# A change to a kernel

A Trainium2 kernel in raw Bass. Each change is traced through the code before it is run; then its result is given, and at the end why.

## The inputs

From the reference program:

~~~python
kernel_name = 'mk_vit_tower_d1_tok_img1024_r4_778d4a'
~~~

The reference program's inputs, by name, type and shape:

~~~text
x: float32 [128, 3, 96, 96]
L0_tok_pixel_masks: float32 [4, 1, 168, 168]
L0_tok_conv_w: float32 [256, 3, 14, 14]
L0_tok_class_emb: float32 [256]
L0_tok_la_ln_q_g: float32 [256]
L0_tok_la_ln_q_b: float32 [256]
L0_tok_la_wq: float32 [256, 256]
L0_tok_la_ln_kv_g: float32 [256]
L0_tok_la_ln_kv_b: float32 [256]
L0_tok_la_wkv: float32 [256, 512]
L0_tok_la_proj_w: float32 [256, 256]
L0_tok_la_proj_b: float32 [256]
L0_tok_ga_ln_q_g: float32 [256]
L0_tok_ga_ln_q_b: float32 [256]
L0_tok_ga_wq: float32 [256, 256]
L0_tok_ga_ln_kv_g: float32 [256]
L0_tok_ga_ln_kv_b: float32 [256]
L0_tok_ga_wkv: float32 [256, 512]
L0_tok_ga_proj_w: float32 [256, 256]
L0_tok_ga_proj_b: float32 [256]
L0_tok_mod_w: float32 [256, 256]
L0_tok_mod_b: float32 [256]
L0_attn_ln_g: float32 [256]
L0_attn_ln_b: float32 [256]
L0_attn_f_in_w: float32 [1024, 256]
L0_attn_f_conv_w: float32 [512, 4]
L0_attn_f_conv_b: float32 [512]
L0_attn_f_xproj_w: float32 [48, 512]
L0_attn_f_dt_w: float32 [512, 16]
L0_attn_f_dt_b: float32 [512]
L0_attn_f_A_log: float32 [512, 16]
L0_attn_f_D_skip: float32 [512]
L0_attn_f_out_w: float32 [256, 512]
L0_attn_b_in_w: float32 [1024, 256]
L0_attn_b_conv_w: float32 [512, 4]
L0_attn_b_conv_b: float32 [512]
L0_attn_b_xproj_w: float32 [48, 512]
L0_attn_b_dt_w: float32 [512, 16]
L0_attn_b_dt_b: float32 [512]
L0_attn_b_A_log: float32 [512, 16]
L0_attn_b_D_skip: float32 [512]
L0_attn_b_out_w: float32 [256, 512]
L0_ffn_gate_w: float32 [8, 256]
L0_ffn_expert_w: float32 [8, 256, 256]
~~~

## The kernel

This version passes the check below. Parts that the changes do not touch are left out, as marked.

~~~python
from contextlib import ExitStack
import concourse.bass as bass
from concourse import mybir
ALU = mybir.AluOpType
ACT = mybir.ActivationFunctionType
AX = mybir.AxisListType
F32 = mybir.dt.float32
BF16 = mybir.dt.bfloat16
B, C, H, DH = 128, 256, 8, 32
P = 128
CH = C // P
W4, K9 = 4, 9
# ... lines 13 to 18 left out
L, DI, NS, R = 5, 512, 16, 16
ST = L - 1
DC = DI // P
NX = R + 2 * NS
GB = P // NS
NG = B // GB
E8 = 8
# ... lines 26 to 37 left out
KS = 12 * GB
# ... lines 39 to 52 left out
def tower(nc, a, out):
    top = ExitStack()
    with top:
        def sb(name, shape, dt=F32, ctx=top):
            return ctx.enter_context(nc.sbuf_tensor(name, shape, dt))
        def sem(name):
            return top.enter_context(nc.semaphore(name))
        ps = top.enter_context(nc.psum_tensor("ps", [P, 8 * 512], F32))
        def bank(n, lo=0, hi=512, p=P):
            return ps[0:p, n * 512 + lo:n * 512 + hi]
# ... lines 63 to 66 left out
        inw = sb("inw", [P, 2, CH, 2 * DI])
        xpw = sb("xpw", [P, 2, DC, NX])
        dtw = sb("dtw", [33, 2, DI])
        expA = sb("expA", [P, 2, DI])
        gatew = sb("gatew", [P, CH, E8])
        hbuf = sb("hbuf", [P, L, C])
        maskb = sb("maskb", [P, GB, NS])
        selb = sb("selb", [KS, 2, P], BF16)
# ... lines 75 to 78 left out
        dparts = nc.dram_tensor("dparts", (NG, 6, GB, ST * DI), BF16, kind="Internal").ap()
        uparts = nc.dram_tensor("uparts", (NG, 6, GB, ST * DI), BF16, kind="Internal").ap()
        bparts = nc.dram_tensor("bparts", (NG, 12, GB, 2 * L * P), BF16, kind="Internal").ap()
        NY = 3 * 32 + GB
        yscr = nc.dram_tensor("yscr", (NG, 2, NY, DI), F32, kind="Internal").ap()
# ... lines 84 to 152 left out
        def halves(n):
            return ps[:, :].rearrange("p (a n) -> p a n", n=1024)[:, 0:CH, n * 512:n * 512 + P]
# ... lines 155 to 161 left out
        with nc.Block() as block:
            @block.sync
            def _(sp):
# ... lines 165 to 189 left out
                for d in range(2):
                    sp.dma_start(inw[:, d], a["in_wT"][d].rearrange("(h p) n -> p h n", p=P)).then_inc(s_late, 16)
                    sp.dma_start(xpw[:, d], a["xproj_wT"][d].rearrange("(c p) n -> p c n", p=P)).then_inc(s_late, 16)
                    for g in range(GB):
                        sp.dma_start(expA[g * NS:(g + 1) * NS, d], a["A_logT"][d]).then_inc(s_late, 16)
# ... lines 195 to 201 left out
            def _(pool):
# ... lines 203 to 210 left out
                for j in range(NG):
# ... lines 212 to 216 left out
                pool.tensor_copy(selb[:, :, :], sel[:, :, :]).then_inc(s_const, 1)
# ... lines 218 to 233 left out
            def _(pe):
# ... lines 235 to 301 left out
                def agg_turned(w):
# ... lines 303 to 305 left out
                    elif w < W4 - 1:
# ... lines 307 to 410 left out
                for t in range(L):
# ... lines 412 to 414 left out
                    for h in range(CH):
                        mm = pe.transpose(ps[:, h * 1024 + t * B:h * 1024 + (t + 1) * B], xn[:, t, h * P:(h + 1) * P],
# ... lines 417 to 419 left out
            def _(act):
# ... lines 421 to 425 left out
                act.sem_inc(emb_free, 2)
                act.sem_inc(kv_free, 2)
                act.sem_inc(red_kept, 2)
# ... lines 429 to 452 left out
                def exponential(w):
                    act.wait_ge(sc_ready, w + 1)
                    act.activation(ex[:, :, :], sc[:, :, :], ACT.Exp, scale=QSCALE).then_inc(ex_ready, 1)
# ... lines 456 to 468 left out
                embedded(1, [[lambda: copy_offset(2)], [], [lambda: exponential(0), lambda: copy_offset(3)]])
                keys_values(1)
                for w in (2, 3):
                    embedded(w, [[lambda: agg_copied(w - 2)], [], [lambda: exponential(w - 1)], [lambda: lo_copied(w - 2)],
# ... lines 473 to 477 left out
                exponential(3)
# ... lines 479 to 481 left out
                act.activation(expA[:, :, :], expA[:, :, :], ACT.Exp).then_inc(expA_ready, 1)
# ... lines 483 to 488 left out
                act.activation(gex[:, :, :], gsc[:, :, :], ACT.Exp, scale=QSCALE).then_inc(gex_ready, 1)
# ... lines 490 to 492 left out
            def _(dve):
                ch = Chain(dve, d_chain)
                dve.memset(onesc[:, :], 1.0 / C)
                dve.sem_inc(tr_free, 2)
                dve.sem_inc(kvs_free, 2)
                dve.sem_inc(q_free, 1)
                def gain(i):
# ... lines 500 to 502 left out
                    for h in range(CH):
                        dve.tensor_scalar(wall[:, h, o:o + n], wall[:, h, o:o + n], col(s + "_g", h), None,
                                          ALU.mult).then_inc(s_wg, 1)
# ... lines 506 to 513 left out
                def window_mean(w):
# ... lines 515 to 529 left out
                    dve.tensor_scalar(redw[:, q, :, :], redt[:, 0, :, :], 1.0 / K9, None,
                                      ALU.mult).then_inc(red_ready, 1)
# ... lines 532 to 535 left out
                def query(w):
# ... lines 537 to 539 left out
                    dve.scalar_tensor_tensor(out=qn[:, :], in0=bank(T_Q, 0, C), scalar=rstd[:, K9:K9 + 1],
                                             in1=brow[:, 0:C], op0=ALU.mult, op1=ALU.add).then_inc(q_free, 1)
                    dve.wait_ge(q_free, w + 2)
                def multiplied(w, lo_, hi_):
                    dve.wait_ge(kv_free, 2 + 9 * w + hi_)
                    return ch.mark(dve.tensor_tensor(prod[:, lo_:hi_, :], kvs[:, w % 2, lo_:hi_, 0:C],
                                                     qn[:, :].unsqueeze(1).to_broadcast([P, hi_ - lo_, C]), ALU.mult))
# ... lines 547 to 550 left out
                def attention_begin(w):
# ... lines 552 to 560 left out
                    m_q = ch.mark(dve.tensor_tensor(prod[:, K9 - 1, :], qn[:, :], brow[:, 512:512 + C], ALU.mult))
# ... lines 562 to 572 left out
                    for t in range(K9):
                        last = ch.mark(dve.bn_aggr(mv[:, t, :], st[:, t, :]))
                    m_2 = multiplied(w, 6, 9)
                    ch.upto(last)
                    dve.tensor_scalar(veps[:, 0:K9], mv[:, 0:K9, 1], EPS, None, ALU.add).then_inc(veps_ready, 1)
                    ch.upto(scored(w, 6, 9, m_2))
                def softmax(w):
                    rk = rstd[:, 0:K9].unsqueeze(2).to_broadcast([P, K9, H])
                    dve.wait_ge(rstd_ready, 2 * w + 2)
                    ch.link(dve.tensor_tensor(sc[:, :, :], sc[:, :, :], rk, ALU.mult))
# ... lines 583 to 587 left out
                def attention_end(w):
# ... lines 589 to 593 left out
                    ch.link(dve.tensor_tensor(ex[:, :, :], ex[:, :, :],
                                              sm[:, :].unsqueeze(1).to_broadcast([P, K9, H]), ALU.mult))
                    ch.link(dve.tensor_tensor(ex[:, :, :], ex[:, :, :], rk, ALU.mult))
                    dve.wait_ge(kv_free, 2 + 9 * w + 9)
                    if w == W4 - 1:
                        for lo_, hi_ in PARTS3:
                            dve.tensor_tensor(prod[:, lo_:hi_, :].rearrange("p k (h d) -> p (k h) d", h=H),
                                              kvs[:, q, lo_:hi_, C:2 * C].rearrange("p k (h d) -> p k h d", h=H),
                                              ex[:, lo_:hi_, :].unsqueeze(3).to_broadcast([P, hi_ - lo_, H, DH]),
                                              ALU.mult).then_inc(prod_ready, 1)
                        return
                    ch.link(dve.tensor_tensor(prod[:, :, :].rearrange("p k (h d) -> p (k h) d", h=H),
                                              kvs[:, q, :, C:2 * C].rearrange("p k (h d) -> p k h d", h=H),
                                              ex[:, :, :].unsqueeze(3).to_broadcast([P, K9, H, DH]), ALU.mult))
                    dve.sem_inc(kvs_free, 1)
# ... lines 609 to 624 left out
                def token_stats(lo_, hi_):
                    marks = [ch.mark(dve.bn_stats(xst[:, t, :], hbuf[:, t, :])) for t in range(lo_, hi_)]
                    for t, k in zip(range(lo_, hi_), marks):
                        ch.upto(k)
                        last = ch.mark(dve.bn_aggr(xmv[:, t, :], xst[:, t, :]))
                    ch.upto(last)
                    dve.tensor_scalar(xv[:, lo_:hi_], xmv[:, lo_:hi_, 1], 1.0 + EPS, EPS * EPS, ALU.mult,
                                      ALU.add).then_inc(xv_ready, 1)
                def token_normed(lo_, hi_, k):
                    dve.wait_ge(xr_ready, k)
                    for t in range(lo_, hi_):
                        dve.tensor_scalar(xn[:, t, :], hbuf[:, t, :], xmv[:, t, 0:1], xr[:, t:t + 1], ALU.subtract,
                                          ALU.mult).then_inc(xn_ready, 1)
# ... lines 638 to 666 left out
                ch.link(dve.scalar_tensor_tensor(out=gqn[:, :], in0=gqraw[:, :], scalar=grs[:, W4:W4 + 1],
                                                 in1=brow[:, C:2 * C], op0=ALU.mult, op1=ALU.add))
                def class_scores(lo_, hi_, keys):
                    ch.link(dve.tensor_tensor(prod[:, lo_:hi_, :], keys,
                                              gqn[:, :].unsqueeze(1).to_broadcast([P, hi_ - lo_, C]), ALU.mult))
# ... lines 672 to 674 left out
                m_b = ch.mark(dve.tensor_tensor(prod[:, K9 - 1, :], gqn[:, :], brow[:, 1024:1024 + C], ALU.mult))
# ... lines 676 to 688 left out
                def by_rstd(dst, src):
                    for w in range(W4):
                        ins = dve.tensor_scalar(dst[:, w, :], src[:, w, :], grs[:, W4 - 1 - w:W4 - w], None, ALU.mult)
# ... lines 692 to 701 left out
                ch.link(dve.tensor_tensor(gex[:, :, :], gex[:, :, :], gmx[:, :].unsqueeze(1).to_broadcast([P, W4, H]), ALU.mult))
                by_rstd(gex, gex)
                dve.wait_ge(gkv_copied, W4)
                for lo_, hi_ in ((0, 2), (2, W4)):
                    dve.tensor_tensor(prod[:, lo_:hi_, :].rearrange("p k (h d) -> p (k h) d", h=H),
                                      gkvs[:, lo_:hi_, C:2 * C].rearrange("p k (h d) -> p k h d", h=H),
                                      gex[:, lo_:hi_, :].unsqueeze(3).to_broadcast([P, hi_ - lo_, H, DH]),
                                      ALU.mult).then_inc(gag_ready, 1)
# ... lines 710 to 719 left out
        siluz = sb("siluz", [P, 2, L, DI])
        skip = sb("skip", [P, 2, L, DI])
        CT = sb("CT", [P, 2, L, B])
        NR = 3
        NZ = 7
        pre = ExitStack()
        du = sb("du", [P, 2, 2, DI], ctx=pre)
        res = sb("res", [P, 2, 2, DI], ctx=pre)
        pt = sb("pt", [P, NR, 3, 2, DI], BF16, ctx=pre)
        diagD = sb("diagD", [P, 2, DC, P], ctx=pre)
        xnT = sb("xnT", [P, CH, L * B], ctx=pre)
        bz = sb("bz", [P, L * P], BF16, ctx=pre)
        acc = sb("acc", [P, 2, L * B], ctx=pre)
        dbl = sb("dbl", [NX, 2, L * B], ctx=pre)
        dtT = sb("dtT", [33, 2, L * B], ctx=pre)
        bd = sb("bd", [P, L, GB, NS], ctx=pre)
        cd = sb("cd", [P, L, GB, NS], ctx=pre)
        bct = sb("bct", [P, 2, L, NX], ctx=pre)
        xcT = sb("xcT", [P, 2, DC, L * B], ctx=pre)
        ez = sb("ez", [P, NZ, DI], ctx=pre)
        rc = sb("rc", [P, NZ, DI], ctx=pre)
        bhi = sb("bhi", [P, 2, L * P], BF16, ctx=pre)
        bmi = sb("bmi", [P, 2, L * P], BF16, ctx=pre)
        blo = sb("blo", [P, 2, L * P], BF16, ctx=pre)
        cbp = sb("cbp", [P, 2, L, NS], ctx=pre)
# ... lines 745 to 751 stand in the diff
        drows = sb("drows", [KS, 2, ST * DI], BF16, ctx=scn)
        urows = sb("urows", [KS, 2, ST * DI], BF16, ctx=scn)
# ... lines 754 to 760 stand in the diff
        bz_ready = sem("bz_ready")
        diag_ready, xnT_copied, x_chain = sem("diag_ready"), sem("xnT_copied"), sem("x_chain")
        xi_ready, acc_begun, acc_ready, xc_ready = sem("xi_ready"), sem("acc_begun"), sem("acc_ready"), sem("xc_ready")
        z_ready, z_copied, dbl_ready, dbl_copied = sem("z_ready"), sem("z_copied"), sem("dbl_ready"), sem("dbl_copied")
        dtT_set, bc_ready, bct_ready = sem("dtT_set"), sem("bc_ready"), sem("bct_ready")
        cd_ready, cdT_ready, CT_ready = sem("cd_ready"), sem("cdT_ready"), sem("CT_ready")
        bd_ready, bhi_ready, bres_ready, bmi_ready = sem("bd_ready"), sem("bhi_ready"), sem("bres_ready"), sem("bmi_ready")
        blo_ready, b_stored = sem("blo_ready"), sem("b_stored")
        dp_ready, xt_ready, ab_done, ez_ready, ln_ready = sem("dp_ready"), sem("xt_ready"), sem("ab_done"), sem("ez_ready"), sem("ln_ready")
        one_ready, lost_ready = sem("one_ready"), sem("lost_ready")
        rc_ready, delta_ready, u_ready, skip_ready = sem("rc_ready"), sem("delta_ready"), sem("u_ready"), sem("skip_ready")
        hi_ready, res_ready, mid_ready, low_ready = sem("hi_ready"), sem("res_ready"), sem("mid_ready"), sem("low_ready")
        p_stored = [sem(f"p_stored{r}") for r in range(NR)]
        STEPS = [(0, 0), (0, 1), (0, 2), (1, 0), (1, 1), (0, 3), (1, 2), (1, 3), (0, 4), (1, 4)]
        ITEMS = [(d, k if d == 0 else L - 1 - k) for d, k in STEPS]
        NI = len(ITEMS)
        def step(n):
            return STEPS[n][1]
        def kinds(n):
            return (0 if step(n) >= 1 else 1), (2 if step(n) < ST else 1)
        def stores(n):
            lo_, hi_ = kinds(n)
            return 3 * (hi_ - lo_)
        def stored(r, n):
            return 16 * sum(stores(m) for m in range(r, n, NR))
        XI_SLOT = [0, 1, 2, 3, 0, 1, 3, 0]
        DP_BANK = [4, 5, 6, 7, 4, 5, 4, 5, 4, 5]
        Z_BANK = [3, 6, 7, 4, 5, 6, 7, 4, 5, 4]
        XP_SLOT, BC_SLOT, CD_SLOT = [2, 0], [1, 1], [1, 3]
        def wide(slot, lo=0, hi=1024, p=P):
            return ps[0:p, slot * 1024 + lo:slot * 1024 + hi]
        def prepare_tensor(pe):
            def xi(n):
                d, c = divmod(n, DC)
                for lo_, hi_ in ((0, 512), (512, L * B)):
                    for h in range(CH):
                        mm = pe.matmul(wide(XI_SLOT[n], lo_, hi_), inw[:, d, h, c * P:(c + 1) * P],
                                       xnT[:, h, lo_:hi_], start=(h == 0), stop=(h == CH - 1))
                mm.then_inc(xi_ready, 1)
            def z(n):
                d, t = ITEMS[n]
                for h in range(CH):
                    mm = pe.matmul(bank(Z_BANK[n]), xnT[:, h, t * B:(t + 1) * B], inw[:, d, h, DI:2 * DI],
# ... lines 804 to 823 left out
            def xt(n):
# ... lines 825 to 829 left out
                for c in range(DC):
                    mm = pe.matmul(wide(n % 2, DI + c * P, DI + (c + 1) * P), xcT[:, d, c, t * B:(t + 1) * B],
# ... lines 832 to 910 left out
        def prepare_scalar(act):
            act.wait_ge(xnT_ready, 1)
            act.activation(xnT[:, 0, :], ps[:, 0:L * B], ACT.Identity,
                           scale=col("ln_g", 0), bias=col("ln_b", 0)).then_inc(xnT_copied, 1)
            def conv_begin(n):
# ... lines 916 to 919 left out
                act.activation(acc[:, n % 2, :], wide(XI_SLOT[n], 0, L * B), ACT.Identity,
                               scale=col(f"cw{d}", 4 * c + 3), bias=col(f"cb{d}", c)).then_inc(acc_begun, 1)
# ... lines 922 to 951 left out
            def softplus_terms(n):
                absolute(n)
                act.wait_ge(ab_done, n + 1)
                act.activation(ez[:, n % NZ, :], ez[:, n % NZ, :], ACT.Exp, scale=-1.0).then_inc(ez_ready, 1)
# ... lines 956 to 1046 left out
        def prepare_gpsimd(pool):
# ... lines 1048 to 1052 left out
            for d in range(2):
                pool.tensor_tensor(diagD[:, d, :, :], ident[:, :].unsqueeze(1).to_broadcast([P, DC, P]),
                                   col(f"D{d}", 0, DC).unsqueeze(2).to_broadcast([P, DC, P]), ALU.mult).then_inc(diag_ready, 1)
            mask4 = maskb[:, :, :].unsqueeze(1).to_broadcast([P, L, GB, NS])
            flat = bd[:, :, :, :].rearrange("p t g n -> p (t g n)")
            def b_spread(d):
                pool.wait_ge(bct_ready, d + 1)
                if d == 1:
                    pool.wait_ge(blo_ready, 1)
                pool.tensor_tensor(bd[:, :, :, :], bct[:, d, :, R:R + NS].unsqueeze(2).to_broadcast([P, L, GB, NS]),
                                   mask4, ALU.mult).then_inc(bd_ready, 1)
            def c_spread(d):
                pool.wait_ge(bct_ready, d + 1)
                if d == 1:
                    pool.wait_ge(cdT_ready, 1)
                pool.tensor_tensor(cd[:, :, :, :], bct[:, d, :, R + NS:NX].unsqueeze(2).to_broadcast([P, L, GB, NS]),
                                   mask4, ALU.mult).then_inc(cd_ready, 1)
            def b_rest(d):
                pool.wait_ge(bhi_ready, d + 1)
                pool.wait_ge(bd_ready, d + 1)
                pool.tensor_tensor(flat, flat, bhi[:, d, :], ALU.subtract).then_inc(bres_ready, 1)
            def b_low(d):
                pool.wait_ge(bmi_ready, d + 1)
                pool.wait_ge(bres_ready, d + 1)
                pool.tensor_tensor(blo[:, d, :], flat, bmi[:, d, :], ALU.subtract).then_inc(blo_ready, 1)
            b_spread(0)
            c_spread(0)
            b_rest(0)
            b_low(0)
            c_spread(1)
            b_spread(1)
            b_rest(1)
# ... lines 1085 to 1091 stand in the diff
                              ALU.mult, ALU.add).then_inc(xnT_copied, 1)
            for n in range(2 * DC):
                d, c = divmod(n, DC)
                dve.wait_ge(acc_begun, n + 1)
                for back in range(1, 4):
                    m = (L - back) * B
                    o = back * B
                    at = 1024 * XI_SLOT[n] + (0 if d == 0 else o)
                    dst = acc[:, n % 2, (o if d == 0 else 0):(o if d == 0 else 0) + m]
                    ins = dve.scalar_tensor_tensor(out=dst, in0=ps[:, at:at + m], scalar=col(f"cw{d}", 4 * c + 3 - back),
                                                   in1=dst, op0=ALU.mult, op1=ALU.add)
                    if back < 3:
                        ch.link(ins)
                    else:
                        ins.then_inc(acc_ready, 1)
            def c_dot_b(d):
                dve.wait_ge(bct_ready, d + 1)
                ch.link(dve.tensor_tensor(cbp[:, d, :, :], bct[:, d, :, R:R + NS], bct[:, d, :, R + NS:NX], ALU.mult))
                return ch.mark(dve.tensor_reduce(cb[:, d, :], cbp[:, d, :, :], AX.X, ALU.add))
            def lost(n):
                dve.wait_ge(one_ready, n + 1)
                dve.scalar_tensor_tensor(out=rc[:, n % NZ, :], in0=rc[:, n % NZ, :], scalar=-1.0, in1=ez[:, n % NZ, :],
                                         op0=ALU.add, op1=ALU.subtract).then_inc(lost_ready, 1)
            def above(n):
                dve.wait_ge(lost_ready, n + 1)
                dve.scalar_tensor_tensor(out=rc[:, n % NZ, :], in0=bank(DP_BANK[n]), scalar=0.0, in1=rc[:, n % NZ, :],
# ... lines 1118 to 1126 left out
            def u_(n):
# ... lines 1128 to 1132 left out
                dve.tensor_tensor(du[:, q, 1, :], du[:, q, 0, :], wide(n % 2, 0, DI), ALU.mult).then_inc(u_ready, 1)
# ... lines 1134 to 1141 left out
            def skip_(n):
                d, t = ITEMS[n]
                dve.wait_ge(u_ready, n + 1)
                dve.scalar_tensor_tensor(out=skip[:, d, t, :], in0=du[:, n % 2, 1, :], scalar=cb[:, d, t:t + 1],
                                         in1=wide(n % 2, DI, 2 * DI), op0=ALU.mult, op1=ALU.add).then_inc(skip_ready, 1)
# ... lines 1147 to 1169 left out
                if more:
                    lost(n + 5)
                skip_(n)
                if more:
                    above(n + 5)
                low(n)
                if n == 4:
                    delta_(5)
                    u_(5)
        w_landed, sum_done, gated_done = sem("w_landed"), sem("sum_done"), sem("gated_done")
        y_landed = [sem(f"y_landed{t}") for t in range(L)]
        ORDER = [2, 0, 4, 1, 3]
        NIL = ((0, 0), (L - 1, 1))
        def y_sum(eng, d, t):
            if (t, d) not in NIL:
                eng.wait_ge(y_landed[t], 32 if t in (0, L - 1) else 64)
                eng.tensor_tensor(skip[:, d, t, :], skip[:, d, t, :], ytok[:, d, t, :], ALU.add).then_inc(sum_done, 1)
        d_landed = [sem(f"d_landed{q}") for q in range(2)]
        u_landed = [sem(f"u_landed{q}") for q in range(2)]
        e_ready, e_free, da_ready = sem("e_ready"), sem("e_free"), sem("da_ready")
        bu_ready, bu_used = sem("bu_ready"), sem("bu_used")
        m2_done, m3_done, m4_done = sem("m2_done"), sem("m3_done"), sem("m4_done")
        s3_ready, h3_copied = sem("s3_ready"), sem("h3_copied")
        c_staged, padded, y_zeroed = sem("c_staged"), sem("padded"), sem("y_zeroed")
        y_done = [sem(f"y_done{k}") for k in range(2)]
        y_copied = [sem(f"y_copied{k}") for k in range(2)]
# ... lines 1196 to 1203 stand in the diff
            if not isinstance(n, int) or n > 0:
                eng.wait_ge(s_, n)
        def token(s_, d):
            return s_ if d == 0 else L - 1 - s_
        def pairs(eng, body):
            body(0, True, False)
            with eng.Fori(1, NPAIR - 1) as i:
                body(i, False, False)
            body(NPAIR - 1, False, True)
        def load_delta(sp, g, q, lo_, hi_):
            sp.dma_start(drows[KS // 2:KS, q, lo_ * DI:hi_ * DI],
                         dparts[bass.ds(g, 1), :, :, lo_ * DI:hi_ * DI].rearrange("g k i n -> (g k i) n")).then_inc(d_landed[q], 16)
        def load_u(sp, g, q, lo_, hi_):
            for k, n in ((0, 6), (6, 4), (10, 2)):
                sp.dma_start(urows[k * GB:(k + n) * GB, q, lo_ * DI:hi_ * DI],
                             uparts[bass.ds(g, 1), 0:n, :, lo_ * DI:hi_ * DI].rearrange("g k i n -> (g k i) n")).then_inc(u_landed[q], 16)
        def load_b(sp, g, q):
            sp.dma_start(brows[:, q], bparts[bass.ds(g, 1)].rearrange("g k i n -> (g k i) n")).then_inc(u_landed[q], 16)
        def load_rows(sp, g, q):
            load_delta(sp, g, q, 0, ST)
            load_u(sp, g, q, 0, ST)
            load_b(sp, g, q)
        def prepare_sync(sp):
            def store_b(d):
                sp.wait_ge(blo_ready, d + 1)
                for k, src in enumerate([bhi, bhi, bhi, bmi, bmi, blo]):
                    sp.dma_start(bparts[:, 2 * k + d, :, d * L * P:(d + 1) * L * P], src[:, d, :]).then_inc(b_stored, 16)
            def store(n):
                d, r = ITEMS[n][0], n % NR
                lo_, hi_ = kinds(n)
                sp.wait_ge(low_ready, n + 1)
                for kind in range(lo_, hi_):
                    o = (step(n) - 1 + kind) * DI
                    for k in range(3):
                        sp.dma_start((dparts, uparts)[kind][:, 2 * k + d, :, o:o + DI],
                                     pt[:, r, k, kind]).then_inc(p_stored[r], 16)
            sp.wait_ge(bz_ready, 1)
            for d in range(2):
                for k in range(6):
                    sp.dma_start(bparts[:, 2 * k + d, :, (1 - d) * L * P:(2 - d) * L * P], bz[:, :]).then_inc(b_stored, 16)
            store_b(0)
            for n in range(5):
                store(n)
            store_b(1)
            for n in range(5, 8):
                store(n)
            sp.wait_ge(b_stored, 16 * 24)
            sp.wait_ge(p_stored[0], stored(0, 7))
            sp.wait_ge(p_stored[2], stored(2, 7))
            sp.wait_ge(xc_ready, 2 * DC)
            sp.wait_ge(bc_ready, 2)
            sp.wait_ge(dp_ready, NI)
            sp.wait_ge(cdT_ready, 2)
            load_delta(sp, 0, 0, 0, 2)
            load_u(sp, 0, 0, 0, 3)
            load_b(sp, 0, 0)
# ... lines 1260 to 1265 left out
            load_delta(sp, 0, 0, 2, ST)
            load_u(sp, 0, 0, 3, ST)
            load_delta(sp, 1, 1, 0, ST)
            load_u(sp, 1, 1, 0, ST)
            load_b(sp, 1, 1)
        def scan_sync(sp):
            def store_y(g, k):
                sp.wait_ge(y_copied[k], g + 1)
                sp.dma_start(yscr[bass.ds(g, 1), k], yst[0:NY, k, :]).then_inc(y_stored[k], 16)
            def gather_y(k):
                sp.wait_ge(y_stored[k], 16 * (NG - 1))
                for j in range(4):
                    d, s_ = j % 2, 2 * k + 1 + j // 2
                    t = token(s_, d)
                    sp.dma_start(ytok[0:(NG - 1) * GB, d, t, :],
                                 yscr[0:NG - 1, k, 32 * j:32 * j + GB, :]).then_inc(y_landed[t], 16)
            def last_y(k):
                sp.wait_ge(y_copied[k], NG)
                for j in (2, 3, 0, 1):
                    d, s_ = j % 2, 2 * k + 1 + j // 2
                    t = token(s_, d)
                    sp.dma_start(ytok[(NG - 1) * GB:B, d, t, :],
                                 yst[32 * j:32 * j + GB, k, :]).then_inc(y_landed[t], 16)
            def load_outw(k):
                sp.dma_start(outw[:, :, :, :].rearrange("p d c n -> p (d c) n")[:, bass.ds(k, 1), :],
                             a["out_wT"].rearrange("d (c p) n -> p (d c) n", p=P)[:, bass.ds(k, 1), :]).then_inc(w_landed, 16)
            def load_expw(k):
                sp.dma_start(expw[:, :, bass.ds(k * C, C)],
                             a["expert_wT"].rearrange("(h p) n -> p h n", p=P)[:, :, bass.ds(k * C, C)]).then_inc(w_landed, 16)
            def body(i, first, last):
                if not first and not last:
                    load_expw(i - 1)
                    load_outw(i - 1)
                if last:
                    for k in (E8 - 2, E8 - 1):
                        load_expw(k)
                        load_outw(k)
# ... lines 1303 to 1309 stand in the diff
                    else:
                        store_y(g, 0)
                    if last and q == 0:
                        gather_y(0)
                    if not (first and q == 0):
                        store_y(g - 1, 1)
                    if last and q == 1:
                        gather_y(1)
            pairs(sp, body)
# ... lines 1319 to 1329 stand in the diff
                if j < 6:
                    pe.wait_ge(bu_used, 6 * g + j + 1)
                    b_ = 2 + j % 2
                else:
                    need(pe, h3_copied, 2 * g + j - 7)
                    b_ = j - 2
                mm = pe.matmul(bank(b_), brows[:, q, o * P:(o + 1) * P], urows[:, q, v:v + DI],
                               start=True, stop=(j < 6), skip_group_check=True)
                if j < 6:
                    mm.then_inc(bu_ready, 1)
            def add_decayed(g, q, d):
                pe.wait_ge(m3_done, 2 * g + d + 1)
                pe.matmul(bank(4 + d), ident[:, :], gb_at(q, 4 + d), start=False, stop=True,
                          skip_group_check=True).then_inc(s3_ready, 1)
            def outputs(g, q, k):
                need(pe, y_copied[k], g)
                if isinstance(g, int) and g == 0:
                    pe.wait_ge(y_zeroed, 1)
                if k == 0:
                    pe.wait_ge(c_staged, g + 1)
                    pe.wait_ge(bu_used, 2 + 6 * g + 2)
                    pe.wait_ge(m2_done, 2 * g + 2)
                else:
                    pe.wait_ge(m4_done, 2 * g + 2)
                for j in range(4):
                    d, s_ = j % 2, 2 * k + 1 + j // 2
                    mm = pe.matmul(ps[32 * j:32 * j + GB, (6 + k) * 512:(7 + k) * 512], cst[:, q, d, token(s_, d), :],
                                   gb_at(q, 4 * k + j), start=True, stop=True)
                mm.then_inc(y_done[k], 1)
# ... lines 1359 to 1422 stand in the diff
                act.activation(yst[0:NY, k, :], bank(6 + k, p=NY), ACT.Copy).then_inc(y_copied[k], 1)
            def stage_c(g, q):
                need(act, y_done[1], g - 1)
                act.activation(cst[:, q, :, :, :].rearrange("p d t b -> p (d t) b"),
                               CT[:, :, :, bass.ds(g * GB, GB)].rearrange("p d t b -> p (d t) b"),
                               ACT.Copy).then_inc(c_staged, 1)
            def copy_state(g, d):
# ... lines 1430 to 1456 stand in the diff
        def scan_gpsimd(pool):
            pool.wait_ge(xc_ready, 2 * DC)
            pool.wait_ge(bc_ready, 2)
            for q in range(2):
# ... lines 1461 to 1467 stand in the diff
                    pool.wait_ge(bu_used, 2 + 6 * g + j + 1)
                if s_ == 2:
                    need(pool, y_done[0], g)
                elif s_ == 3:
# ... lines 1472 to 1478 stand in the diff
                    g = 2 * i + q
                    for d in range(2):
                        decayed(g, q, 2, d)
                    if not (first and q == 0):
                        for d in range(2):
                            decayed(g - 1, 1 - q, 4, d)
                    for d in range(2):
                        decayed(g, q, 3, d)
            pairs(pool, body)
        def scan_vector(dve):
            dve.wait_ge(z_copied, 7)
# ... lines 1490 to 1506 stand in the diff
                dve.tensor_tensor(gb[:, d, :], da[:, d, :], bank(2 + d), ALU.mult).then_inc(bu_used, 1)
            def state(g, q, s_, d):
                j = 2 * s_ + d
                dve.wait_ge(bu_ready, 6 * g + j + 1)
                if s_ == 1:
                    need(dve, m2_done, 2 * g + d - 1)
                    dve.wait_ge(bu_used, 2 + 6 * g + d + 1)
                else:
                    dve.wait_ge(m2_done, 2 * g + d + 1)
# ... lines 1516 to 1552 stand in the diff
            for d in range(2):
                dve.tensor_tensor(skip[:, d, ORDER[0], :], skip[:, d, ORDER[0], :], siluz[:, d, ORDER[0], :],
                                  ALU.mult).then_inc(gated_done, 1)
        with nc.Block() as block:
            @block.tensor
            def _(pe):
                prepare_tensor(pe)
                scan_tensor(pe)
            @block.scalar
            def _(act):
                prepare_scalar(act)
                scan_scalar(act)
            @block.gpsimd
            def _(pool):
                prepare_gpsimd(pool)
                scan_gpsimd(pool)
            @block.vector
            def _(dve):
                prepare_vector(dve)
                scan_vector(dve)
            @block.sync
            def _(sp):
                prepare_sync(sp)
                scan_sync(sp)
        scn.close()
        fin = ExitStack()
# ... lines 1579 to 1587 left out
        eid = sb("eid", [P, E8], ctx=fin)
        gsco = sb("gsco", [P, L, E8], ctx=fin)
        gtop = sb("gtop", [P, L, E8], ctx=fin)
        gidx = sb("gidx", [P, L, E8], mybir.dt.uint32, ctx=fin)
        gidf = sb("gidf", [P, L], ctx=fin)
        hot = sb("hot", [P, L, E8], ctx=fin)
# ... lines 1594 to 1599 left out
        with nc.Block() as block:
# ... lines 1601 to 1621 left out
            def _(pe):
# ... lines 1623 to 1646 left out
                def experts(n):
                    pe.wait_ge(xt5_copied, n + 1)
                    for h in range(CH):
                        mm = pe.matmul(bank(7, C, C + E8), xfT[:, n % 2, h, :], gatew[:, h, :],
                                       start=(h == 0), stop=(h == CH - 1))
                    mm.then_inc(gate_ready, 1)
                    for k in range(E8 // 2):
# ... lines 1654 to 1656 left out
                        for h in range(CH):
                            mm = pe.matmul(bank(4 + m % 3), xfT[:, n % 2, h, :], expw[:, h, k * 512:(k + 1) * 512],
# ... lines 1659 to 1697 left out
            def _(dve):
                ch = Chain(dve, f_chain)
                for e in range(E8):
# ... lines 1701 to 1703 left out
                def gated(n):
                    t = ORDER[n]
                    for d in range(2):
# ... lines 1707 to 1709 left out
                        dve.tensor_tensor(skip[:, d, t, :], skip[:, d, t, :], siluz[:, d, t, :], ALU.mult).then_inc(gated_done, 1)
                def mixed(n):
                    dve.wait_ge(o_ready, n + 1)
                    dve.scalar_tensor_tensor(out=h1[:, n, :], in0=bank(2 + n % 2, 0, C), scalar=0.5, in1=hbuf[:, ORDER[n], :],
                                             op0=ALU.mult, op1=ALU.add).then_inc(h1_ready, 1)
# ... lines 1715 to 1719 left out
                    dve.tensor_scalar(xf[:, n, :], h1[:, n, :], fmv[:, n, 0:1], frs[:, n:n + 1], ALU.subtract,
                                      ALU.mult).then_inc(xf_ready, 1)
                    dve.wait_ge(xf_ready, n + 1)
                    ch.link(dve.tensor_tensor(mo[:, n, :], h1[:, n, :], xf[:, n, :], ALU.add))
                def chosen(n):
                    dve.wait_ge(gate_ready, n + 1)
                    dve.tensor_copy(gsco[:, n, :], bank(7, C, C + E8)).then_inc(gate_read, 1)
# ... lines 1727 to 1731 left out
                    for k in range(E8 // 2):
                        m = 4 * n + k
                        dve.wait_ge(ex5_ready, m + 1)
                        for e in range(2):
                            ins = dve.scalar_tensor_tensor(out=mo[:, n, :], in0=bank(4 + m % 3, e * C, (e + 1) * C),
                                                           scalar=hot[:, n, 2 * k + e:2 * k + e + 1], in1=mo[:, n, :],
                                                           op0=ALU.mult, op1=ALU.add)
# ... lines 1739 to 1743 left out
                    dve.sem_inc(mo_ready, 1)
# ... lines 1745 to 1755 left out
def lay_out(x):
# ... lines 1757 to 1780 left out
    arrays = {
# ... lines 1782 to 1786 left out
        "gate_wT": g["L0_ffn_gate_w"].T, "expert_wT": g["L0_ffn_expert_w"].transpose(2, 0, 1).reshape(C, E8 * C),
# ... lines 1788 to 1801 left out
~~~

## The check

Each version is built for the chip and then run in the instruction-level simulator with its race detector on. The run must end, and the outputs must be finite and agree with the reference within bounds. A version can fail by a data race, a semaphore race, a deadlock, NaN or inf, wrong values, a read of memory that it has not written, or a refusal by the build. The simulator fills memory that was never written with NaN and refuses most reads of bytes that still belong to an earlier tile.

## Change 1, to the kernel above

~~~diff
--- before.py
+++ after.py
@@ -745,7 +745,7 @@
         cb = sb("cb", [P, 2, L], ctx=pre)
         pre.close()
         outw = sb("outw", [P, 2, DC, C])
-        expw = sb("expw", [P, CH, E8 * C])
+        expw = inw[:, :, :, :].rearrange("p d h n -> p d (h n)")
         ytok = sb("ytok", [P, 2, L, DI])
         scn = ExitStack()
         margin = sb("margin", [P, 64], ctx=scn)
@@ -754,7 +754,7 @@
         brows = sb("brows", [KS, 2, 2 * L * P], BF16, ctx=scn)
         cst = sb("cst", [P, 2, 2, L, GB], ctx=scn)
         margin2 = sb("margin2", [P, 64], ctx=scn)
-        da = sb("da", [P, 10, DI], ctx=scn)
+        da = sb("da", [P, 14, DI], ctx=scn)
         gb = sb("gb", [P, 10, DI], ctx=scn)
         hb = sb("hb", [P, 3, 2, DI], ctx=scn)
         yst = sb("yst", [P, 2, DI], ctx=scn)
@@ -1085,7 +1085,7 @@
             b_low(1)
         def prepare_vector(dve):
             ch = Chain(dve, x_chain)
-            dve.sem_inc(e_free, 2)
+            dve.sem_inc(e_free, 1)
             dve.sem_inc(bu_used, 2)
             dve.wait_ge(xnT_ready, 1)
             dve.tensor_scalar(xnT[:, 1, :], ps[:, 1024:1024 + L * B], col("ln_g", 1), col("ln_b", 1),
@@ -1196,8 +1196,9 @@
         y_stored = [sem(f"y_stored{k}") for k in range(2)]
         NPAIR = NG // 2
         W_ALL = 16 * 2 * E8
-        def da_at(q, j):
-            return da[:, j + (2 if j >= 6 and q == 1 else 0), :]
+        def da_at(q, j, n=1):
+            at = j + (6 if j >= 2 and q == 1 else 0)
+            return da[:, at:at + n, :]
         def gb_at(q, j):
             return gb[:, j + (4 if j in (4, 5) and q == 1 else 0), :]
         def need(eng, s_, n):
@@ -1303,7 +1304,7 @@
                 for q in range(2):
                     g = 2 * i + q
                     if not last:
-                        sp.wait_ge(e_ready, 8 * g + 8)
+                        sp.wait_ge(e_ready, 4 * g + 4)
                         load_rows(sp, g + 2, q)
                     if last and q == 1:
                         last_y(0)
@@ -1319,11 +1320,11 @@
             last_y(1)
             sp.wait_ge(w_landed, W_ALL)
         def scan_tensor(pe):
-            def spread_delta(g, q, j):
-                o = (j // 2) * DI
-                pe.wait_ge(e_free, 8 * g + j + 1)
-                pe.matmul(bank(j % 2), selb[:, j % 2, :], drows[:, q, o:o + DI],
-                          start=True, stop=True).then_inc(e_ready, 1)
+            def spread_pair(g, q, s_):
+                pe.wait_ge(e_free, 4 * g + s_ + 1)
+                for d in range(2):
+                    mm = pe.matmul(bank(d), selb[:, d, :], drows[:, q, s_ * DI:(s_ + 1) * DI], start=True, stop=True)
+                mm.then_inc(e_ready, 1)
             def b_times_u(g, q, j):
                 o = (j % 2) * L + token(j // 2, j % 2)
                 v = (j // 2) * DI
@@ -1359,64 +1360,62 @@
             pe.wait_ge(padded, 2)
             pe.wait_ge(d_landed[0], 16)
             pe.wait_ge(skip_ready, NI - 1)
-            for j in range(4):
-                spread_delta(0, 0, j)
+            for s_ in range(2):
+                spread_pair(0, 0, s_)
             pe.wait_ge(u_landed[0], 16 * 4)
             pe.wait_ge(skip_ready, NI)
-            for j in range(4):
+            for j in range(2):
                 b_times_u(0, 0, j)
             pe.wait_ge(d_landed[0], 16 * 2)
-            for j in range(4, 6):
-                spread_delta(0, 0, j)
+            spread_pair(0, 0, 2)
+            for j in range(2, 4):
+                b_times_u(0, 0, j)
+            spread_pair(0, 0, 3)
             def body(i, first, last):
                 for q in range(2):
                     g = 2 * i + q
                     after = not (last and q == 1)
+                    if after:
+                        pe.wait_ge(d_landed[1 - q], 16 * (i + q) + (16 if q == 0 else 32))
+                        spread_pair(g + 1, 1 - q, 0)
                     b_times_u(g, q, 4)
+                    b_times_u(g, q, 5)
                     if not (first and q == 0):
                         add_decayed(g - 1, 1 - q, 1)
-                    b_times_u(g, q, 5)
-                    spread_delta(g, q, 6)
+                    if after:
+                        spread_pair(g + 1, 1 - q, 1)
                     if first and q == 0:
                         pe.wait_ge(z_copied, NI)
                         pe.wait_ge(u_landed[0], 16 * 7)
                     b_times_u(g, q, 6)
                     b_times_u(g, q, 7)
-                    spread_delta(g, q, 7)
-                    if after:
-                        pe.wait_ge(d_landed[1 - q], 16 * (i + q) + (16 if q == 0 else 32))
-                        spread_delta(g + 1, 1 - q, 0)
                     outputs(g, q, 0)
                     if after:
                         pe.wait_ge(u_landed[1 - q], 64 * (i + q) + (64 if q == 0 else 112))
                         b_times_u(g + 1, 1 - q, 0)
-                        spread_delta(g + 1, 1 - q, 1)
                         b_times_u(g + 1, 1 - q, 1)
-                        spread_delta(g + 1, 1 - q, 2)
-                        spread_delta(g + 1, 1 - q, 3)
+                        spread_pair(g + 1, 1 - q, 2)
                     if not (first and q == 0):
                         outputs(g - 1, 1 - q, 1)
                     if after:
-                        spread_delta(g + 1, 1 - q, 4)
                         b_times_u(g + 1, 1 - q, 2)
                         b_times_u(g + 1, 1 - q, 3)
+                        spread_pair(g + 1, 1 - q, 3)
                     add_decayed(g, q, 0)
-                    if after:
-                        spread_delta(g + 1, 1 - q, 5)
             def keep_clock(n):
                 for _ in range(n):
                     pe.matmul(bank(0), ident[:, :], expw[:, 0, 0:512], start=True, stop=True)
             pairs(pe, body)
             add_decayed(NG - 1, 1, 1)
             pe.wait_ge(w_landed, W_ALL)
-            pe.wait_ge(e_free, 2 + 8 * NG)
+            pe.wait_ge(e_free, 1 + 4 * NG)
             keep_clock(6)
             outputs(NG - 1, 1, 1)
             keep_clock(3)
         def scan_scalar(act):
-            def exponential(g, q, j):
-                act.wait_ge(e_free, 2 + 8 * g + j + 1)
-                act.activation(da_at(q, j), da_at(q, j), ACT.Exp, scale=-1.0).then_inc(da_ready, 1)
+            def exponentials(g, q, s_):
+                act.wait_ge(e_free, 1 + 4 * g + s_ + 1)
+                act.activation(da_at(q, 2 * s_, 2), da_at(q, 2 * s_, 2), ACT.Exp, scale=-1.0).then_inc(da_ready, 1)
             def copy_y(g, k):
                 act.wait_ge(y_done[k], g + 1)
                 act.wait_ge(y_stored[k], 16 * g)
@@ -1430,27 +1429,26 @@
                 act.wait_ge(s3_ready, 2 * g + d + 1)
                 need(act, m4_done, 2 * g + d - 1)
                 act.activation(hb[:, 2, d, :], bank(4 + d), ACT.Copy).then_inc(h3_copied, 1)
-            for j in range(4):
-                exponential(0, 0, j)
+            for s_ in range(4):
+                exponentials(0, 0, s_)
             def body(i, first, last):
                 for q in range(2):
                     g = 2 * i + q
                     after = not (last and q == 1)
+                    if after:
+                        exponentials(g + 1, 1 - q, 0)
                     if not (first and q == 0):
                         copy_state(g - 1, 1)
-                    exponential(g, q, 4)
-                    exponential(g, q, 5)
                     stage_c(g, q)
-                    exponential(g, q, 6)
-                    exponential(g, q, 7)
+                    if after:
+                        exponentials(g + 1, 1 - q, 1)
                     copy_y(g, 0)
                     if after:
-                        for j in range(3):
-                            exponential(g + 1, 1 - q, j)
+                        exponentials(g + 1, 1 - q, 2)
                     if not (first and q == 0):
                         copy_y(g - 1, 1)
                     if after:
-                        exponential(g + 1, 1 - q, 3)
+                        exponentials(g + 1, 1 - q, 3)
                         copy_state(g, 0)
             pairs(act, body)
             copy_y(NG - 1, 1)
@@ -1461,7 +1459,7 @@
                 pool.memset(drows[0:KS // 2, q, :], 0.0).then_inc(padded, 1)
             def decayed(g, q, s_, d):
                 j = 2 * (s_ - 1) + d
-                pool.wait_ge(da_ready, 8 * g + j + 1)
+                pool.wait_ge(da_ready, 4 * g + s_)
                 if s_ == 4:
                     pool.wait_ge(h3_copied, 2 * g + d + 1)
                 else:
@@ -1472,7 +1470,7 @@
                     need(pool, y_done[1], g - 1)
                 else:
                     need(pool, y_done[1], g)
-                pool.tensor_tensor(gb_at(q, j), da_at(q, j), hb[:, s_ - 2, d, :],
+                pool.tensor_tensor(gb_at(q, j), da_at(q, j)[:, 0, :], hb[:, s_ - 2, d, :],
                                    ALU.mult).then_inc({2: m2_done, 3: m3_done, 4: m4_done}[s_], 1)
             def body(i, first, last):
                 for q in range(2):
@@ -1490,17 +1488,16 @@
             dve.memset(ps[:, 6 * 512:8 * 512], 0.0).then_inc(y_zeroed, 1)
             dve.wait_ge(delta_ready, NI)
             dve.wait_ge(skip_ready, NI)
-            def argument(g, q, j):
-                dve.wait_ge(e_ready, 8 * g + j + 1)
-                if j in (2, 3):
-                    need(dve, m2_done, 2 * g + j - 3)
-                elif j in (4, 5):
-                    need(dve, m3_done, 2 * g + j - 5)
-                elif j >= 6:
-                    need(dve, m4_done, 2 * g + j - 9)
-                dve.tensor_tensor(da_at(q, j), bank(j % 2), expA[:, j % 2, :], ALU.mult).then_inc(e_free, 1)
+            def arguments(g, q, s_):
+                dve.wait_ge(e_ready, 4 * g + s_ + 1)
+                if s_ == 0:
+                    need(dve, bu_used, 2 + 6 * g - 4 if isinstance(g, int) and g == 0 else 6 * g - 2)
+                else:
+                    need(dve, (m2_done, m3_done, m4_done)[s_ - 1], 2 * g - 2)
+                dve.tensor_tensor(da_at(q, 2 * s_, 2), ps[:, 0:1024].rearrange("p (d n) -> p d n", d=2), expA[:, :, :],
+                                  ALU.mult).then_inc(e_free, 1)
             def decayed_1(g, q, d):
-                dve.wait_ge(da_ready, 8 * g + d + 1)
+                dve.wait_ge(da_ready, 4 * g + 1)
                 if d == 0:
                     need(dve, y_done[0], g)
                 dve.wait_ge(bu_ready, 6 * g + d + 1)
@@ -1516,37 +1513,36 @@
                     need(dve, m3_done, 2 * g + d - 1)
                 dve.tensor_tensor(hb[:, s_ - 1, d, :], gb[:, 2 * (s_ - 1) + d, :], bank(2 + d),
                                   ALU.add).then_inc(bu_used, 1)
-            for j in range(3):
-                argument(0, 0, j)
+            for s_ in range(3):
+                arguments(0, 0, s_)
             decayed_1(0, 0, 0)
             decayed_1(0, 0, 1)
-            argument(0, 0, 3)
+            arguments(0, 0, 3)
             for d in range(2):
                 state(0, 0, 1, d)
             def body(i, first, last):
                 for q in range(2):
                     g = 2 * i + q
                     after = not (last and q == 1)
-                    argument(g, q, 4)
-                    argument(g, q, 5)
-                    argument(g, q, 6)
+                    if after:
+                        arguments(g + 1, 1 - q, 0)
                     state(g, q, 2, 0)
-                    argument(g, q, 7)
+                    if after:
+                        arguments(g + 1, 1 - q, 1)
                     state(g, q, 2, 1)
                     if after:
-                        for j in range(3):
-                            argument(g + 1, 1 - q, j)
-                        for d in range(2):
-                            decayed_1(g + 1, 1 - q, d)
-                        argument(g + 1, 1 - q, 3)
+                        arguments(g + 1, 1 - q, 2)
+                        decayed_1(g + 1, 1 - q, 0)
+                        decayed_1(g + 1, 1 - q, 1)
+                        arguments(g + 1, 1 - q, 3)
                         for d in range(2):
                             state(g + 1, 1 - q, 1, d)
             pairs(dve, body)
             for d in range(2):
                 dve.wait_ge(s3_ready, 2 * (NG - 1) + d + 1)
-                dve.wait_ge(da_ready, 8 * (NG - 1) + 6 + d + 1)
+                dve.wait_ge(da_ready, 4 * NG)
                 dve.wait_ge(y_done[1], NG - 1)
-                dve.tensor_tensor(gb_at(1, 6 + d), da_at(1, 6 + d), bank(4 + d), ALU.mult).then_inc(m4_done, 1)
+                dve.tensor_tensor(gb_at(1, 6 + d), da_at(1, 6 + d)[:, 0, :], bank(4 + d), ALU.mult).then_inc(m4_done, 1)
             for d in range(2):
                 y_sum(dve, d, ORDER[0])
             dve.wait_ge(sum_done, 2)
~~~

### Trace

1. The diff, in order:
- `expw` stops being an allocation and becomes a view of `inw`. This moves `ytok` and every `scn` buffer.
- `da` grows from 10 to 14 rows of DI.
- `e_free` starts at 1, not 2.
- `da_at` takes `n` and returns a 3-D slice; rows 2..7 get a second copy at 8..13 for q = 1.
- The SP wait becomes `e_ready >= 4g+4`.
- `spread_delta` becomes `spread_pair`: banks 0 and 1, one `e_ready`.
- The PE prologue and body are reordered; the tail wait is `1 + 4*NG`.
- ScalarE works on pairs: `e_free`, `da_ready`.
- GpSimd waits `da_ready >= 4g+s_` and indexes `[:, 0, :]`.
- VectorE `arguments` writes two rows from banks 0..1. Its waits change to `bu_used`, `m2_done`, `m3_done`, `m4_done`; the prologue and body are reordered.

2. Shape of the `expw` view. `inw` is [P, 2, 2, 1024] fp32 = 16384 bytes. The view is [P, 2, 2048], and `expw` was [P, 2, 8*256] = [P, 2, 2048]. They are equal, so the slices in `load_expw`, `keep_clock` and `experts` stay in bounds.

3. Can `load_expw(0)` overwrite `inw` while `xi` or `z` still reads it? The first call is in SP body i = 1. Body 0 has already passed `sp.wait_ge(e_ready, 4 * g + 4)` with g = 0 and 1, so `e_ready >= 8`. Those increments sit on scan matmuls issued after all of `prepare_tensor`. The Trainium skill's TensorE page says matmuls start and complete in program order, so the `inw` reads are finished. `inw`'s own fill belongs to the earlier block. Closed.

4. Semaphore counts for the pairs. PE `spread_pair(0,0,0)` waits for 1 and gets the seed. Pair 1 waits for 2, given by `arguments(0,0,0)`. ScalarE waits for 2 for its first pair: seed plus one increment. In a middle group g = 5, s = 2, PE waits for 23, ScalarE for 24, and VectorE for `e_ready` 23. At the tail NG = 16, so 1 + 64 = 65 = seed plus 64 pairs. SP with g = 0 needs 4, met by `spread_pair(0,0,3)`. The counts agree.

5. Does the new order deadlock? In the prologue VectorE runs arguments 0, 1, 2, then `decayed_1` twice, then arguments 3. PE issues pairs 0 and 1, b_times_u 0 and 1, pair 2, b_times_u 2 and 3 (needing `bu_used` 3 and 4, from the seed of 2 and the `decayed_1` calls), then pair 3. Argument 2 needs only pair 2. `decayed_1` needs `bu_ready` 1 and 2, issued before pair 2. In body g = 0, `spread_pair(1,1,0)` needs `e_free` 5, given by `arguments(0,0,3)`. No cycle shows.

6. Reuse of `da`. Rows 0 and 1 are shared by both q. `arguments(g,q,0)` needs `bu_used >= 6g-2`; for g = 1 that is 4 = seed 2 + both `decayed_1(0)`. For s = 1 and g = 2, `m2_done >= 2` covers both reads of group 0, which used the same copy. Top row: 7 + 6 = 13 of 14. This part is sound.

7. Now the moved allocations. Bytes per partition from the start of `pre`, in declaration order: `du` 0..8192, `res` ..16384, `pt` ..34816, `diagD` ..38912, `xnT` ..44032, `bz` ..45312, `acc` ..50432, `dbl` ..55552, `dtT` ..60672, `bd` ..63232, `cd` ..65792, `bct` ..67712, `xcT` ..88192, `ez` ..102528, `rc` ..116864.

8. Before the change, after `pre.close()`: `outw` 0..8192, `expw` ..24576, `ytok` ..45056, `margin` ..45312, `drows` ..53504, `urows` ..61696, `brows` ..66816, `cst` ..67456, `margin2` ..67712, `da` ..88192. So `drows` began exactly at `acc`, and `da` lay exactly on `xcT`. SP's guards before the first loads, `xc_ready`, `bc_ready`, `dp_ready`, `cdT_ready` and `b_stored`, name the users of `acc`, `dbl`, `dtT`, `bd` and `cd`. The old layout and the waits fit each other, which supports this stacked placement.

9. After the change: `outw` 0..8192, `ytok` ..28672, `margin` ..28928, `drows` 28928..37120, `urows` ..45312, `brows` ..50432, `cst` ..51072, `margin2` ..51328, `da` ..80000. `drows` now lies on `pt` and `diagD`, and `urows` on `diagD`, `xnT` and `bz`.

10. Is `pt` finished when `drows` is written? `pt` slots are 6144 bytes: slot 2 is 28672..34816. It holds items 2, 5 and 8. Item 8 is `(0, 4)`: `kinds(8)` = (0, 1), three stores. SP prints `for n in range(5, 8): store(n)` and then `load_delta(sp, 0, 0, 0, 2)`, so `store(8)` was not among the issued stores. The load writes `drows[48:96, 0, 0:1024]`, bytes 28928..30976. Item 8's kind 0 pieces for k = 0 and 1 lie at 28672..29696 and 30720..31744. They overlap.

11. Does any wait close it? `stored(2, 7)` counts items 2 and 5 only; item 8 is excluded. `dp_ready >= NI` counts the dt projections. `store(7)` waited `low_ready >= 8`, that is items 0..7. `xc_ready`, `bc_ready` and `cdT_ready` concern other buffers. Nothing orders the writing of `pt[:, 2]` for item 8, nor its later store DMA, against this load. Lines 1260 to 1265 are not shown, but they come after the load and cannot protect it.

12. GpSimd has the same conflict. `scan_gpsimd` waits `xc_ready >= 8` and `bc_ready >= 2`, then does `pool.memset(drows[0:KS // 2, q, :], 0.0)`. Partitions 0..47 of 28928..37120 cover nearly all of `pt` slot 2 and part of `diagD`. Neither wait says that slot 2's stores have landed or that `xt` has read `diagD`. The zeroes can reach `dparts` or `uparts`.

13. `urows` q = 0 is 37120..41216, over the end of `diagD` and the start of `xnT`. The load of `urows` waits for no `skip_ready` or `z_ready`. The body of `z` reads `xnT`. The exact order of the late `z` and `xt` calls is left out, so this one remains a probable second conflict.

14. Operands: `arguments` reads PSUM once and SBUF once, fp32, 1024 elements across banks 0 and 1, and the `expA` shape [P, 2, 512] matches. Each matmul stays in one bank. No refusal shows.

15. Weighing. The pairing and the alias itself hold. Removing the 16 KiB of `expw` slides `drows` onto live `pt` slot 2 while the waits still guard the old neighbours. The memset and the load are unordered with item 8's writes and stores on every schedule. The forecast is a data race in SBUF, ahead of the wrong values that it could also cause.

Verdict before the run: it fails with a data race (chance of passing: 5 in 100).

### Result

The version failed with a data race.

~~~text
RaceCondition: Single-core race (core 0)
WRITE(drows) without proper synchronization with prior op READ(pt) that updates p_stored2 to 16, but this WRITE only waited on p_stored2 >= 0. The prior op is SDMA packets on HWDGE queue of SP (qSPDynamicHW) engines 0,1,2,3,4,5,6,7,8,9,10,11,12,13,14,15 (#86 on engine 0).
Prior Instruction I-3414 :  SP DMACopy wait:S[low_ready]>=3 out=[dt.bfloat16@dparts_set+512:[[98304, 16], [2048, 8], [1, 512]]] in=[dt.bfloat16@pt_set+6144:[[9216, 128], [1, 1], [1, 512]]] queue=qSPDynamicHW mode=Copy oob_is_err=True cce_op=AluOpType.bypass single_packet=False ant_dge_precooked=False  update:S[p_stored2]+=16
Current Instruction I-2624 :  PL Memset wait:S[bc_ready]>=2 out=[dt.bfloat16@drows_set:[[4096, 48], [1, 2048]]] mode=Const constant=0  update:S[padded]++1
~~~

## Trying a fix

Step 12 found it: I-2624 clears `drows` over slot 2 of `pt`, I-3414's source, without `p_stored2`. `drows` needs its old offset 45312. Separately, `e_ready >= 4g+4` now precedes `b_times_u(g, q, 4)` to `7`, whose `urows` and `brows` `load_rows` overwrites; `y_done[0]` follows them.

~~~diff
--- before.py
+++ after.py
@@ -749,5 +749,6 @@
         ytok = sb("ytok", [P, 2, L, DI])
         scn = ExitStack()
-        margin = sb("margin", [P, 64], ctx=scn)
+        margin = sb("margin", [P, 64 + 1024], ctx=scn)
+        hb = sb("hb", [P, 3, 2, DI], ctx=scn)
         drows = sb("drows", [KS, 2, ST * DI], BF16, ctx=scn)
         urows = sb("urows", [KS, 2, ST * DI], BF16, ctx=scn)
@@ -757,5 +758,4 @@
         da = sb("da", [P, 14, DI], ctx=scn)
         gb = sb("gb", [P, 10, DI], ctx=scn)
-        hb = sb("hb", [P, 3, 2, DI], ctx=scn)
         yst = sb("yst", [P, 2, DI], ctx=scn)
         bz_ready = sem("bz_ready")
@@ -1305,5 +1305,5 @@
                     g = 2 * i + q
                     if not last:
-                        sp.wait_ge(e_ready, 4 * g + 4)
+                        sp.wait_ge(y_done[0], g + 1)
                         load_rows(sp, g + 2, q)
                     if last and q == 1:
~~~

`margin` and `hb` fill 28672..45312, so `drows` to `margin2` regain their old offsets; `yst` ends at 120960, below its old 125056. `hb` is first written after `e_ready` 4, behind the second delta load, which likely follows the last `pt` stores. `outputs(g, q, 0)` needs no later load, so the new SP wait should close no cycle. The left-out users of `ez` and `rc`, under `da` and `gb`, are the main risk. Chance of passing: 72 in 100.

The patched version passed the check.

The run confirms, in the simulator alone and not on a chip, that the moved layout and the new SP wait pass together; neither hunk was tested alone. The layout cures the reported race. `y_done[0]` orders `urows` and `brows` but also holds back `load_delta`, whose `drows` reads end with pair 3, so that load is ordered later than its own buffer needs. That `hb` follows the last `pt` stores rests on left-out lines.

## Why change 1 failed

The rule: bytes taken over from an earlier buffer may be written only after the last read or write of that buffer on those bytes, a pending DMA's included. Item 2's kind 0 piece for k = 0 is bytes 28672..29696, and the memset starts at 28928. Before the change the memsets for the two q hit `acc` and the start of `dbl`; that version passed with the same waits, `xc_ready` and `bc_ready`.

The code shows a second fault, which no message reported. A load may refill `urows` and `brows` only after the matmuls that read them. Before, `spread_delta(g, q, 7)` came after `b_times_u(g, q, 7)`, so 8g+8 on `e_ready` covered those reads; `spread_pair(g, q, 3)` is issued ahead of them.

A chip could be harmed: engines and DMAs run independently, and zeroes could land before the store has read `pt`, corrupting `dparts`.

The trace in hindsight. Steps 7 to 9 decided it by laying out both regions; step 12 then named the reported pair. The sizes recount correctly. Steps 10, 11 and 15 stress item 8, while the message names item 2's store; both use slot 2. Step 11 rests partly on left-out calls behind `dp_ready`, and step 13 on the left-out order of `z` and `xt`, which the result does not settle. The patched version has neither conflict at those addresses: `drows` starts at 45312 and `urows` at 53504 again. Step 4 checked that the SP count is reached, but not which reads still came before it; that left the refill of `urows` and `brows` unseen. So the statement in step 15 that the pairing holds is false for change 1 as it stood: it holds in the patched version, with the SP wait changed. The pass supports the pairing and the `inw` alias of steps 3 to 6 in the simulator, with the SP wait changed.

To carry over. When a buffer in a stacked SBUF region becomes an alias or changes size, recompute the byte range of each later buffer. Check that its first writes, memsets on other engines included, are ordered after the last reads and writes of the earlier buffer on the bytes it now covers, pending DMA stores among them. When instructions are reordered, also check which reads each semaphore count still follows.
